# A change to a kernel

A Trainium2 kernel in raw Bass. Each change is traced through the code before it is run; then its result is given, and at the end why.

## The inputs

The reference program's inputs, by name, type and shape:

~~~text
x: float32 [128, 128, 128]
adj: float32 [128, 128, 128]
L0_gnn_W: float32 [128, 128]
L0_gnn_b: float32 [128]
L0_ffn_Wr: float32 [128, 8]
L0_ffn_br: float32 [8]
L0_ffn_ln_g: float32 [8, 128]
L0_ffn_ln_b: float32 [8, 128]
L0_ffn_W1: float32 [8, 128, 512]
L0_ffn_b1: float32 [8, 512]
L0_ffn_W2: float32 [8, 512, 128]
L0_ffn_b2: float32 [8, 128]
~~~

## The kernel

This version passes the check below. Parts that the changes do not touch are left out, as marked.

~~~python
# ... lines 1 to 4 stand in the diff
F32, F16, BF16 = mybir.dt.float32, mybir.dt.float16, mybir.dt.bfloat16
I32, U32, U8 = mybir.dt.int32, mybir.dt.uint32, mybir.dt.uint8
ALU = mybir.AluOpType
ACT = mybir.ActivationFunctionType
AX = mybir.AxisListType
P = 128
EPS = 1e-5
TINY = 1.2e-38
WSCALE = 64.0
GPU = 4
ACT_HI = 10
XN = 4
WB = 16
RING_A, RING_B = 6, 12
AHEAD = 9
HINTS, HINTS_LEFT = 6, 12
WEIGHTS_AT = 16512
def ge(eng, sem, count, most=None):
    if isinstance(count, int) and most is not None:
        count = min(count, most)
    if not isinstance(count, int) or count > 0:
        eng.wait_ge(sem, count)
# ... lines 27 to 46 left out
class Weights:
# ... lines 48 to 51 left out
        self.at, self.order, self.left, self.loaded, self.lists = {}, order, 0, 0, lists
    def load(self):
        flat = self.table[:, :, :].rearrange("o t n -> o (t n)")
        self.eng.load(self.regs, flat[0:1, 2 * self.loaded:2 * self.loaded + 4])
        self.loaded += 2
    def values(self, u):
        if u not in self.at:
            for k, reg in enumerate(self.regs):
                self.at.setdefault(u + k // 2, []).append(self.eng.snap(
                    reg, min_val=0, max_val=7 * self.stride, guaranteed_mod_val=0, out_of_modulus=256))
        return self.at[u]
    def ahead(self):
        for u, n, place in itertools.islice(self.order, HINTS):
# ... lines 65 to 67 left out
    def of(self, u, n, place):
        self.left -= 1
        return self.bytes[:, bass.ds(self.at[u][n] + 2 * place, 2 * P)].bitcast(F16)
# ... lines 71 to 77 left out
def gnn_moe(nc, x, adj, gnn_w, gnn_b, wr, br, ln_g, ln_b, w1, b1, w2, b2, out):
    B, N, D = out.shape
    E, _, H = w1.shape
    HJ = H // P
    TOKENS = B * N
    UNITS = B // GPU
# ... lines 84 to 117 stand in the diff
        ones_tw = sb("ones_tw", [P, P], F16)
        neg_half = sb("neg_half", [P, 4 * GPU])
        iota_e = sb("iota_e", [P, B, E], BF16)
        iota_lo = sb("iota_lo", [P, P, WB], F16)
# ... lines 122 to 124 left out
        round_base = sb("round_base", [P, ROUNDS])
# ... lines 126 to 129 left out
        gnn_v_in = sb("gnn_v_in", [P, P])
        wr_in = sb("wr_in", [P, E])
        wr_sb = sb("wr_sb", [P, LW])
        centre = sb("centre", [P, P])
# ... lines 134 to 160 stand in the diff
        xn = sb("xn", [P, XN, P])
        with ExitStack() as a:
            x_in = sb("x_in", [P, RING_A, GPU, P], where=a)
            adj_in = sb("adj_in", [P, RING_A, GPU, P], where=a)
# ... lines 165 to 181 left out
        slot_i = sb("slot_i", [P, B], I32)
        part_i = sb("part_i", [P, B], I32)
        q_h = sb("q_h", [P, B], F16)
# ... lines 185 to 193 stand in the diff
        sums = by_round[:, 0:ROUNDS * (LISTS + 1)].rearrange("p (n s) -> p n s", n=ROUNDS)
        based = onehot[:, :, :].rearrange("p q c -> p (q c)")[:, 0:ROUNDS * LISTS].rearrange(
# ... lines 196 to 206 stand in the diff
            hi_step = sb("hi_step", [P, 2, ACT_HI, LISTS + 1], F16, where=early)
            hi_ge = sb("hi_ge", [P, 2, LISTS + 1, DVE_HI], F16, where=early)
        tile_row = sb("tile_row", [P, RING_B, ROW])
        xh = sb("xh", [P, 3, P], F16)
        xl = sb("xl", [P, 3, P], F16)
        hid_h = sb("hid_h", [P, 3, 2, HJ, P], F16)
# ... lines 213 to 218 stand in the diff
        adj_ld = [sem(f"adj_ld{r}") for r in range(RING_A)]
# ... lines 220 to 226 stand in the diff
        prep_ps, prep_ok = sem("prep_ps"), sem("prep_ok")
        (stats1_ok, mv1_ok, stats2_ok, mv2_ok, z_ok, y_ok, adjT_ps, adjT_ok, dinv_ok, xs_ok, xd_ok,
         agg_ps, agg_ok, gnn_ps, relu_ok, x1_ok, scale_ok, x1T_ps, x1T_ok, lg_ps, lg_ok) = (sem("a_" + n) for n in (
             "stats1", "mv1", "stats2", "mv2", "z", "y", "adjT_ps", "adjT", "dinv", "xs", "xd",
             "agg_ps", "agg", "gnn_ps", "relu", "x1", "scale", "x1T_ps", "x1T", "lg_ps", "lg"))
        link, pool_link, gap_ok, exp_ok, share_ok, wab_ok, pairs_ok, count_ps, count_ok, total_ps, tiles_ok, tiles_ps = (
            sem("r_" + n) for n in ("link", "pool_link", "gap", "exp", "share", "wab", "pairs", "count_ps", "count",
                                    "total_ps", "tiles", "tiles_ps"))
        before_ok, base_ok, slot_ps = (sem("r_" + n) for n in ("before", "base", "slot_ps"))
        hot_eq, wide_ok = sem("r_hot_eq"), sem("r_wide")
        slot_ok, hot_ok, step_ok, acc_ps, acc_used, list_ok, table_ok = (sem("r_" + n) for n in (
            "slot", "hot", "step", "acc_ps", "acc_used", "list", "table"))
        w1h_ok, w1l_ok, w2h_ok, w2l_ok = (sem("w_" + n) for n in ("w1h", "w1l", "w2h", "w2l"))
        w2s_ok, b1_ok = sem("w_w2s"), sem("w_b1")
# ... lines 241 to 246 stand in the diff
        SMALL = 8
        LEAN = 10
        W_LOAD, W_STEP = UNITS - 1, UNITS + 2
        W1_BANK, W1_FREED = (0, 1, 2, 3, 2, 3, 0, 1), (0, 0, 0, 0, 3, 4, 1, 2)
        CONSTS, SEEDS = 14, 3
# ... lines 252 to 257 left out
        def _(sp):
            def step(t):
# ... lines 260 to 265 left out
                if t.active[STORE]:
                    u, m, r = t.unit(STORE)
                    ge(sp, x1_ok, u + 1)
                    sp.dma_start(pick(rows_u, u)[:, :, 0:D], x1[:, r]).then_inc(rows_st[r], 16)
# ... lines 270 to 273 left out
            def experts_weights(n):
                half = slice(n % 2 * (E // 2), (n % 2 + 1) * (E // 2))
                rows_of = slice(half.start * HJ, half.stop * HJ)
                if n < 2:
                    sp.dma_start(w1_f[:, half, :], w1.rearrange("e p h -> p e h")[:, half, :]).then_inc(w1_ld[n], 16)
# ... lines 279 to 294 stand in the diff
            pool.memset(centre[:, :], -1.0 / D).then_inc(wr_zero, 1)
            pool.memset(ident[:, :], 0.0).then_inc(ident_ok, 1)
            pool.wait_ge(ident_ok, 1)
            pool.affine_select(out=ident[:, :], in_=ident[:, :], compare_op=ALU.not_equal, fill=1.0, base=0,
                               pattern=[[-1, P]], channel_multiplier=1).then_inc(ident_ok, 1)
            pool.wait_ge(wr_zero, 2)
            pool.affine_select(out=centre[:, :], in_=centre[:, :], compare_op=ALU.not_equal, fill=1.0 - 1.0 / D, base=0,
                               pattern=[[-1, P]], channel_multiplier=1).then_inc(wr_zero, 1)
            pool.wait_ge(ident_ok, 2)
            pool.affine_select(out=lean[:, :], in_=ident[:, :], compare_op=ALU.not_equal, fill=-1.0, base=1 - P,
                               pattern=[[0, P]], channel_multiplier=1).then_inc(lean_ok, 1)
# ... lines 306 to 310 left out
            pool.affine_select(out=b1_row[0:E, :, P - 1], in_=b1_row[0:E, :, P - 1], compare_op=ALU.not_equal, fill=1.0,
                               base=0, pattern=[[-1, E]], channel_multiplier=1).then_inc(lean_ok, 1)
# ... lines 313 to 315 left out
            pool.affine_select(out=b1_row[32:32 + E, :, P - 1], in_=b1_row[32:32 + E, :, P - 1],
                               compare_op=ALU.not_equal, fill=1.0, base=0, pattern=[[-1, E]],
                               channel_multiplier=1).then_inc(lean_ok, 1)
# ... lines 319 to 322 left out
            pool.iota(iota_e[...], pattern=[[0, B], [1, E]], base=-E, channel_multiplier=0,
                      allow_small_or_imprecise_dtypes=True).then_inc(pool_ok, 1)
            pool.wait_ge(pool_ok, 2)
            def const(ins):
                ins.then_inc(consts, 1)
            def tables(t):
                if t == SEEDS:
                    pool.memset(before[:, :], 1.0).then_inc(filled, 1)
                    pool.memset(later[:, :], 1.0).then_inc(filled, 1)
                    pool.wait_ge(filled, 2)
                    pool.affine_select(out=before[:, :], in_=before[:, :], compare_op=ALU.is_gt, fill=0.0,
                                       base=0, pattern=[[1, P]], channel_multiplier=-1).then_inc(filled, 1)
                    pool.affine_select(out=later[:, :], in_=later[:, :], compare_op=ALU.is_gt, fill=0.0,
                                       base=0, pattern=[[1, B]], channel_multiplier=-1).then_inc(filled, 1)
                    pool.memset(ones_tw[:, :], 1.0).then_inc(filled, 1)
# ... lines 338 to 345 stand in the diff
                    const(pool.affine_select(out=before[:, :], in_=before[:, :], compare_op=ALU.not_equal, fill=-FAR,
                                             base=0, pattern=[[1, P]], channel_multiplier=-1))
                    const(pool.memset(ones_h[:, :], 1.0))
                    small_ones(((pair_no, [[1, PAIRS]], 0, 0), (low_no, [[1, P]], 0, 0)))
# ... lines 350 to 356 stand in the diff
                for ap, pattern, base, per_row in some:
# ... lines 358 to 364 stand in the diff
                    last = pool.memset(a_ends[:, a:a + 1], float(end))
                const(last)
            def high_biases():
# ... lines 368 to 370 left out
                pool.tensor_scalar(b1_hl[0:E, :], b1_in[0:E, :], WSCALE, None, ALU.mult).then_inc(b1_ok, 1)
                pool.wait_ge(b1_ok, 1)
                pool.tensor_scalar(b1_hl[32:32 + E, :], b1_in[32:32 + E, :], WSCALE, None, ALU.mult).then_inc(b1_ok, 1)
                pool.wait_ge(b1_ok, 2)
                pool.tensor_scalar(b2_h[32:33], b2_in[32:33], WSCALE, None, ALU.mult).then_inc(b2_ok, 1)
# ... lines 376 to 378 left out
            def step(t):
                if t.active[STAT1] or t.active[STAT2]:
                    u, m, r = t.unit(0)
                    cols = slice(0 if t.active[STAT1] else 2 * GPU, 4 * GPU if t.active[STAT2] else 2 * GPU)
# ... lines 383 to 398 left out
            for e in range(E):
                pool.wait_ge(w2s_ok, e + 1)
                pool.tensor_tensor(wts[:, e, W2L:W2L + H], w2_f[:, e, :], wts[:, e, W2H:W2H + H],
                                   ALU.subtract).then_inc(w2l_ok, 1)
            made = [0]
            def then(ins):
                made[0] += 1
                ins.then_inc(pool_link, 1)
                pool.wait_ge(pool_link, made[0])
            s = {n: t[:, :] for n, t in sm.items()}
            pool.wait_ge(share_ok, 1)
            then(pool.tensor_tensor(s["w2"], s["e"], s["w1"], ALU.mult))
            pool.tensor_tensor(s["t1"], s["first"], s["w1"], ALU.mult)
# ... lines 412 to 445 stand in the diff
                act.dma_start(dst, src).then_inc(loaded, 16)
            small(gnn_w_in[:, :], gnn_w, gnn_ld)
            small(gnn_b_col[:, :], gnn_b.rearrange("(d a) -> d a", a=1), gnn_ld)
# ... lines 449 to 520 left out
            for k in range(first, E):
                halves(k)
                some = slice((k - first) * PAIRS // (E - first), (k - first + 1) * PAIRS // (E - first))
# ... lines 524 to 532 left out
            act.activation(counts[:, :], bank[3][:, SCOLS:SCOLS + PAIRS], ACT.Copy).then_inc(count_ok, 1)
            act.activation(iota_lo[:, :, :], low_no[:, :].unsqueeze(2).to_broadcast([P, P, WB]), ACT.Copy).then_inc(wide_ok, 1)
            act.activation(iota_ge[:, :, :], iota_hi[:, :].unsqueeze(2).to_broadcast([P, LISTS + 1, DVE_HI]),
                           ACT.Copy).then_inc(wide_ok, 1)
            act.wait_ge(slot_ok, 1)
            for n in range(ROUNDS):
                for c in range(ACT_HI):
                    ge(act, acc_ps, WB * (n - 2) + c + 1)
                    act.activation(hi_step[:, n % 2, c], iota_hi[:, :], ACT.Sign,
                                   bias=sm["step_bias"][:, WB * n + c:WB * n + c + 1]).then_inc(step_ok, 1)
            act.activation(gelu_first[:, :], neg_half[0:1, 0:1], ACT.Gelu)
# ... lines 544 to 566 stand in the diff
            pe.wait_ge(ident_ok, 2)
            pe.wait_ge(gnn_sum, 3)
            pe.transpose(bank[3][:, 0:P], gnn_v_in[:, :], ident[:, :]).then_inc(prep_ps, 1)
# ... lines 570 to 572 left out
            pe.matmul(bank[4][:, 2 * E:3 * E], centre[:, :], wr_in[:, :], start=True, stop=True).then_inc(prep_ps, 1)
            def step(t):
# ... lines 575 to 581 left out
                if t.active[GNN]:
# ... lines 583 to 586 left out
                    for c in range(GPU):
                        cols = slice(c * P, (c + 1) * P)
# ... lines 589 to 656 left out
            for n in range(8):
                if n % 4 == 0:
                    pe.wait_ge(before_ok, n // 4 + 1)
                if n == 7:
                    inside_graph(n)
                to_slots(SLOT_BANK[n], ones_tw[:, :], from_before[:, graphs(n), :], stop=True).then_inc(slot_ps, 1)
            for n in range(ROUNDS):
                pe.wait_ge(acc_used, n + 1)
                pe.wait_ge(hot_ok, n + 1)
                for c in range(WB):
                    if c < ACT_HI:
                        pe.wait_ge(step_ok, ACT_HI * n + c + 1)
                    hi = hi_step[:, n % 2, c] if c < ACT_HI else hi_ge[:, n % 2, :, c - ACT_HI]
# ... lines 670 to 698 stand in the diff
                return last
            def turn(u):
                pe.wait_ge(xn_ok, u + 1)
                ge(pe, xl_ok, u - 1)
                pe.transpose(bank[4 + u % 2][:, 0:P], xn[:, u % XN], ident[:, :]).then_inc(xT_ps, 1)
            weights.load()
            for _ in range(3):
# ... lines 706 to 736 stand in the diff
        def _(dve):
            dve.wait_ge(gnn_ld, 32)
            dve.tensor_reduce(gnn_u[:, 0:1], gnn_w_in[:, :], AX.X, ALU.add).then_inc(gnn_sum, 1)
            dve.wait_ge(gnn_sum, 1)
            dve.tensor_scalar(gnn_u[:, 1:2], gnn_b_col[:, :], gnn_u[:, 0:1], 1.0 / D, ALU.subtract,
                              ALU.mult).then_inc(gnn_sum, 1)
# ... lines 743 to 824 left out
            def then(ins):
                made[0] += 1
                ins.then_inc(link, 1)
                dve.wait_ge(link, made[0])
# ... lines 829 to 878 left out
            dve.wait_ge(consts, CONSTS)
            dve.wait_ge(wide_ok, 1)
            dve.tensor_tensor(onehot[:, :, :], iota_q[:, :, :],
                              q_h[:, :].unsqueeze(1).to_broadcast([P, PAIRS, B]), ALU.is_equal).then_inc(pairs_ok, 1)
            dve.wait_ge(exp_ok, 1)
            then(dve.tensor_scalar(s["t2"], s["e"], WSCALE, WSCALE, ALU.mult, ALU.add))
            dve.reciprocal(s["w1"], s["t2"]).then_inc(share_ok, 1)
# ... lines 886 to 906 stand in the diff
                                         banks[:, SLOT_BANK[n]:SLOT_BANK[n] + 2, 0:SCOLS].rearrange(
                                             "p n (c q) -> p n c q", q=PAIRS), AX.X, ALU.min)
            then(last)
# ... lines 910 to 917 left out
            def hot(n):
                cols = slice(WB * n, WB * (n + 1))
# ... lines 920 to 927 left out
                dve.tensor_tensor(lo_hot[:, n % 2], lo_hot[:, n % 2],
                                  number[:, :].unsqueeze(1).to_broadcast([P, P, WB]), ALU.mult).then_inc(hot_ok, 1)
            def keep_sums(n):
                dve.wait_ge(acc_ps, WB * n + WB)
                dve.tensor_copy(sums[:, n, :], bank[3 + n % 2][:, 0:LISTS + 1]).then_inc(acc_used, 1)
            dve.wait_ge(wide_ok, 4)
            hot(0)
            for n in range(1, ROUNDS):
# ... lines 936 to 952 stand in the diff
            def numbers(some):
                nexts = slice(some.start + 1, some.stop + 1)
                then(dve.tensor_tensor(found[:, :, some], sums[:, :, nexts], sums[:, :, some], ALU.subtract))
                then(dve.scalar_tensor_tensor(based[:, :, some], found[:, :, some], 0.0,
                                              round_base[:, :].unsqueeze(2).to_broadcast([P, ROUNDS, some.stop - some.start]),
                                              ALU.is_gt, ALU.mult))
                then(dve.scalar_tensor_tensor(found[:, :, some], found[:, :, some], 0.5, based[:, :, some],
                                              ALU.mult, ALU.add))
# ... lines 961 to 970 stand in the diff
                dve.wait_ge(xh_ok, u + 1)
# ... lines 972 to 987 stand in the diff
                ge(dve, xT_ps, u - XN + 1)
                dve.tensor_scalar(xn[:, u % XN, 0:D - 1], tile_row[:, r, 0:D - 1], tile_row[:, r, D + 1:D + 2],
                                  tile_row[:, r, D:D + 1], ALU.subtract, ALU.mult).then_inc(xn_ok, 1)
# ... lines 991 to 1015 stand in the diff
    import concourse.bacc as bacc
    from concourse.bass_utils import run_bass_kernel_spmd
    nc = bacc.Bacc("TRN2", target_bir_lowering=False, num_devices=1)
# ... lines 1019 to 1028 left out
~~~

## The check

Each version is built for the chip and then run in the instruction-level simulator with its race detector on. The run must end, and the outputs must be finite and agree with the reference within bounds. A version can fail by a data race, a semaphore race, a deadlock, NaN or inf, wrong values, a read of memory that it has not written, or a refusal by the build. The simulator fills memory that was never written with NaN and refuses most reads of bytes that still belong to an earlier tile.

## Change 1, to the kernel above

~~~diff
--- before.py
+++ after.py
@@ -1,4 +1,5 @@
 import itertools
+import math
 from contextlib import ExitStack
 import concourse.bass as bass
 from concourse import mybir
@@ -84,34 +85,63 @@
     UW = GPU * P
     PAIRS = E * (E - 1) // 2
     TW = P
-    LISTS = (TOKENS + PAIRS * (TW - 1)) // TW
-    ROW = D + 4
-    PAD_ROW = TOKENS
+    LISTS = TOKENS // TW
+    EXTRAS = PAIRS - 1
+    HEAD = 6
+    TILES = LISTS + EXTRAS
+    ROW = D + 6
+    base_of = [sum(E - 1 - n for n in range(a)) for a in range(E)]
+    pair_of = [(a, b) for a in range(E) for b in range(a + 1, E)]
     ROUNDS = B // WB
     LW = 104
-    FIRST = AHEAD + 3
+    FIRST = HEAD
     DVE_HI = WB - ACT_HI
     FAR = 32768.0
-    LATE = 96
+    LATE, LATE_TOO = 96, 64
     SCOLS = PAIRS * (B // 8)
     W1H, W1L, W2H, W2L, B2 = 0, H, 2 * H, 3 * H, 4 * H
     WPE = 4 * H + D
-    assert N == P and D == P and B == P and H % TW == 0 and P < LISTS <= 2 * P
-    rows = nc.dram_tensor("token_rows", [TOKENS + 1, ROW], F32).ap()
+    assert N == P and D == P and B == P and H % TW == 0 and LISTS == P and TW == D
+    rows = nc.dram_tensor("token_rows", [TOKENS, ROW], F32).ap()
     x_u, adj_u = x, adj
-    rows_u = rows[0:TOKENS, :].rearrange("(u c n) f -> u n c f", c=GPU, n=P)
-    rows_c = rows[0:TOKENS, :].rearrange("(c n) f -> n c f", n=P)
+    rows_u = rows.rearrange("(u c n) f -> u n c f", c=GPU, n=P)
+    rows_c = rows.rearrange("(c n) f -> n c f", n=P)
     out_rows = out.rearrange("b n d -> (b n) d")
+    def list_of(u):
+        return u if u < HEAD else u - EXTRAS if u >= HEAD + EXTRAS else None
+    def extra_of(u):
+        return u - HEAD + 1 if HEAD <= u < HEAD + EXTRAS else None
+    def experts_of(u):
+        if extra_of(u) is None:
+            return (None, None)
+        a, b = pair_of[extra_of(u)]
+        return (a, b) if base_of[a] == extra_of(u) else (b,)
+    def places_of(u):
+        return len(experts_of(u))
+    def is_based(u):
+        return list_of(u) is not None and u >= HEAD
+    def based_until(u):
+        return sum(is_based(v) for v in range(u + 1))
+    def stored_until(u):
+        return sum(is_based(v) for v in range(u % RING_B, u + 1, RING_B))
     with ExitStack() as ctx:
         def sb(name, shape, dt=F32, where=ctx):
             return where.enter_context(nc.sbuf_tensor(name, shape, dt))
         def sem(name):
             return ctx.enter_context(nc.semaphore(name))
         wts = sb("wts", [P, E, WPE], F16)
+        extra = sb("extra", [P, LISTS * D])
+        taken = [0]
+        def shared(shape, dt=F32):
+            cols = math.prod(shape[1:]) // (1 if dt == F32 else 2)
+            ap = extra[0:shape[0], taken[0]:taken[0] + cols]
+            taken[0] += cols
+            ap = ap if dt == F32 else ap.bitcast(dt)
+            return ap if len(shape) == 2 else ap.rearrange("p (m n) -> p m n", m=shape[1])
         ident = sb("ident", [P, P])
-        lean = sb("lean", [P, P])
-        mix = sb("mix", [P, E, P])
-        b1_row = sb("b1_row", [40, E, P], F16)
+        lean = shared([P, P])
+        mix = shared([P, E, P])
+        b1_row = shared([40, E, P], F16)
         ones_2 = sb("ones_2", [P, P], F16)
         before = sb("before", [P, P], F16)
         ones_h = sb("ones_h", [P, P], F16)
@@ -134,27 +164,33 @@
         br_all = sb("br_all", [P, E])
         ln_in = sb("ln_in", [2 * E, P])
         lnT = sb("lnT", [P, 2 * E])
-        b2_in = sb("b2_in", [64, E, D])
-        b2_h = sb("b2_h", [64, E, D], F16)
-        w1_f = sb("w1_f", [P, E, H])
-        w2_f = sb("w2_f", [P, E, H])
-        b1_in = sb("b1_in", [40, H])
+        b2_in = shared([64, E, D])
+        b2_h = shared([64, E, D], F16)
+        w1_f = shared([P, E, H])
+        w2_f = shared([P, E, H])
+        b1_in = shared([40, H])
         b1_hl = sb("b1_hl", [40, H], F16)
         gelu_first = sb("gelu_first", [1, 1])
-        zero_row = sb("zero_row", [1, ROW])
-        iota_q = sb("iota_q", [P, PAIRS, B], F16)
+        iota_q = shared([P, PAIRS, B], F16)
         pair_no = sb("pair_no", [P, PAIRS], F16)
         later = sb("later", [P, B], F16)
         low_no = sb("low_no", [P, P], F16)
         graph_before = sb("graph_before", [P, B, PAIRS], F16)
-        iota_t = sb("iota_t", [P, 2])
+        iota_t = sb("iota_t", [P, 1])
+        pair_ab = sb("pair_ab", [P, 2, PAIRS])
         a_ends = sb("a_ends", [P, E - 1])
-        logits = sb("logits", [P, B, E])
+        logits = shared([P, B, E])
         list_i = sb("list_i", [P, LISTS], I32)
+        extra_i = sb("extra_i", [P, EXTRAS], I32)
+        extra_at = sb("extra_at", [1, PAIRS], I32)
+        pair_if = sb("pair_if", [P, 2, PAIRS])
+        list_hot = sb("list_hot", [P, PAIRS])
+        list_pair = sb("list_pair", [P, 2, LISTS])
         pe_at = sb("pe_at", [1, LISTS + 1, 2], I32)
-        scales = sb("scales", [P, B, 5])
-        wide = sb("r_wide", [P, B, E])
-        mask = sb("mask", [P, B, E], BF16)
+        scales = sb("scales", [P, B, 7])
+        wide = shared([P, B, E])
+        mask = shared([P, B, E], BF16)
+        assert taken[0] <= LISTS * D
         sm = {n: sb(f"r_{n}", [P, B]) for n in
               ("m1", "m2", "i0", "i1", "e", "w1", "w2", "first", "t1", "t2", "a", "b", "q",
                "t3", "slot", "lo", "hi", "step_bias")}
@@ -185,9 +221,14 @@
         onehot = sb("onehot", [P, PAIRS, B], F16)
         slots = sb("slots", [P, PAIRS, B])
         counts = sb("counts", [P, PAIRS], F16)
-        tiles_i = sb("tiles_i", [P, PAIRS], I32)
-        tiles_f = sb("tiles_f", [P, PAIRS])
-        tiles_end = sb("tiles_end", [P, PAIRS])
+        late_count = sb("late_count", [P, PAIRS], F16)
+        totals = sb("totals", [P, PAIRS])
+        ends = sb("ends", [P, PAIRS])
+        start_i = sb("start_i", [P, PAIRS], I32)
+        start_hi = sb("start_hi", [P, PAIRS], I32)
+        start_lo = sb("start_lo", [P, PAIRS], I32)
+        inside = sb("inside", [P, PAIRS])
+        list_at = sb("list_at", [P, PAIRS])
         lo_h = sb("lo_h", [P, B], F16)
         hi_h = sb("hi_h", [P, B], F16)
         by_round = slots[:, :, :].rearrange("p q c -> p (q c)")
@@ -196,11 +237,12 @@
             "p (n s) -> p n s", n=ROUNDS)
         found = by_round[:, ROUNDS * (LISTS + 1):ROUNDS * (2 * LISTS + 1)].rearrange("p (n s) -> p n s", n=ROUNDS)
         list_f = sb("list_f", [P, LISTS])
-        list_t = sb("list_t", [P, LISTS])
-        after = sb("after", [P, 2, PAIRS])
-        q_of = sb("q_of", [P, 2])
-        ta = sb("ta", [P, 2])
-        tb = sb("tb", [P, 2])
+        list_T = sb("list_T", [P, P])
+        after = sb("after", [P, PAIRS])
+        q_of = sb("q_of", [P, 1])
+        ta = sb("ta", [P, 1])
+        tb = sb("tb", [P, 1])
+        along = sb("along", [P, 3, P], F16)
         with ExitStack() as early:
             from_before = sb("from_before", [P, B, PAIRS], F16, where=early)
             lo_hot = sb("lo_hot", [P, 2, P, WB], F16, where=early)
@@ -213,6 +255,8 @@
         hid_l = sb("hid_l", [P, 3, 2, HJ, P], F16)
         part = sb("part", [P, 2, D])
         result = sb("result", [P, RING_B, D])
+        held = sb("held", [P, HEAD, D])
+        gates = sb("gates", [P, 8, 2])
         banks = ctx.enter_context(nc.psum_tensor("banks", [P, 8, 512], F32))
         bank = [banks[:, n, :] for n in range(8)]
         x_ld = [sem(f"x_ld{r}") for r in range(RING_A)]
@@ -220,7 +264,7 @@
         rows_st = [sem(f"rows_st{r}") for r in range(RING_A)]
         small_ld = sem("small_ld")
         w1_ld, w2_ld = ([sem(f"{n}_ld{half}") for half in range(2)] for n in ("w1", "w2"))
-        pad_st, wab_st = sem("pad_st"), sem("wab_st")
+        wab_st = sem("wab_st")
         filled, consts = sem("filled"), sem("consts")
         wr_zero, gnn_ld, gnn_sum = sem("wr_zero"), sem("gnn_ld"), sem("gnn_sum")
         ident_ok, pool_ok, lean_ok = sem("ident_ok"), sem("pool_ok"), sem("lean_ok")
@@ -241,6 +285,11 @@
         mix_ps, mix_ok, b2_ok = sem("w_mix_ps"), sem("w_mix"), sem("w_b2")
         row_ld = [sem(f"row_ld{r}") for r in range(RING_B)]
         out_st = [sem(f"out_st{r}") for r in range(RING_B)]
+        held_st, held_ok, zero_ok, base_row, gate_ok = (sem("b_" + n) for n in (
+            "held_st", "held", "zero", "base_row", "gate"))
+        lists_T_ps, lists_T_ok, extra_ps, extra_list, extra_ok = (sem("x_" + n) for n in (
+            "T_ps", "T", "ps", "list", "sum"))
+        pair_ok, at_ok = (sem("x_" + n) for n in ("pair", "at"))
         (xn_ok, xT_ps, xh_ok, xl_ok, z_ps, hh_ok, hid_ok, hl_ok, y_ps, part_ok, res_ok) = (sem("b_" + n) for n in (
             "xn", "xT_ps", "xh", "xl", "z_ps", "hh", "hid", "hl", "y_ps", "part", "res"))
         STAT1, XD, GNN, SUM, STAT2, TURN, LOGITS, STORE, SCALED = 0, 1, 2, 3, 5, 4, 5, 6, 7
@@ -279,16 +328,14 @@
                 else:
                     sp.dma_start(w2_cols[:, rows_of], w2_rows[:, rows_of]).then_inc(w2_ld[n % 2], 16)
             steps(sp, RING_A, UNITS, STORE, step)
-            sp.wait_ge(consts, CONSTS)
-            sp.dma_start(rows[TOKENS:TOKENS + 1, :], zero_row[:, :]).then_inc(pad_st, 16)
             sp.wait_ge(scale_ok, UNITS)
             sp.wait_ge(wab_ok, 1)
-            sp.dma_start(rows_c[:, :, D:ROW], scales[:, :, 1:5]).then_inc(wab_st, 16)
-            sp.wait_ge(pad_st, 16)
+            sp.dma_start(rows_c[:, :, D:ROW], scales[:, :, 1:7]).then_inc(wab_st, 16)
             sp.wait_ge(wab_st, 16)
             rows_left(sp)
-            for r in range(RING_B):
-                sp.wait_ge(out_st[r], 16 * ((LISTS - r + RING_B - 1) // RING_B))
+            sp.wait_ge(held_st, 16 * HEAD)
+            for u in range(TILES - RING_B, TILES):
+                sp.wait_ge(out_st[u % RING_B], 16 * stored_until(u))
         @block.gpsimd
         def _(pool):
             pool.memset(wr_sb[:, :], 0.0).then_inc(wr_zero, 1)
@@ -338,8 +385,11 @@
                 if t == SEEDS + 1:
                     pool.wait_ge(filled, 5)
                     pool.memset(later[:, LATE:LATE + 1], 1.0).then_inc(filled, 1)
-                    pool.wait_ge(filled, 6)
+                    pool.memset(later[:, LATE_TOO:LATE_TOO + 1], 1.0).then_inc(filled, 1)
+                    pool.wait_ge(filled, 7)
+                    pool.memset(later[LATE_TOO:LATE_TOO + 1, :], 1.0).then_inc(filled, 1)
                     const(pool.memset(later[LATE:LATE + 1, :], 1.0))
+                    pool.wait_ge(filled, 8)
                     pool.wait_ge(consts, 1)
                     const(pool.memset(ones_tw[LATE:LATE + 1, :], float(TW)))
                     pool.wait_ge(consts, 2)
@@ -350,7 +400,7 @@
                 if t == SEEDS + 2:
                     small_ones(((iota_hi, [[1, LISTS + 1]], -1, 0), (number[:, 0:ACT_HI], [[P, ACT_HI]], 1, 1),
                                 (number[:, ACT_HI:WB], [[2 * P, DVE_HI]], 2 * P * ACT_HI + 2, 2),
-                                (round_base, [[WB * P, ROUNDS]], 0, 0), (iota_t, [[P, 2]], 0, 1)))
+                                (round_base, [[WB * P, ROUNDS]], 0, 0), (iota_t, [[1, 1]], 0, P)))
                 if t == SEEDS + 3:
                     last_tables()
             def small_ones(some):
@@ -358,7 +408,10 @@
                     const(pool.iota(ap[...], pattern=pattern, base=base, channel_multiplier=per_row,
                                     allow_small_or_imprecise_dtypes=True))
             def last_tables():
-                const(pool.memset(zero_row[:, :], 0.0))
+                const(pool.iota(pair_ab[:, 1, :], pattern=[[1, PAIRS]], base=1, channel_multiplier=0,
+                                allow_small_or_imprecise_dtypes=True))
+                for a in range(E - 1):
+                    pool.memset(pair_ab[:, 0, base_of[a]:base_of[a + 1]], float(a + 1))
                 const(pool.memset(pe_at[:, :, :], 0))
                 for a in range(E - 1):
                     end = sum(E - 1 - n for n in range(a + 1))
@@ -412,34 +465,62 @@
             then(pool.tensor_tensor(s["t2"], s["first"], s["w2"], ALU.mult))
             pool.tensor_tensor(s["w1"], s["w1"], s["t1"], ALU.subtract)
             then(pool.tensor_tensor(s["w2"], s["w2"], s["t2"], ALU.subtract))
+            pool.tensor_copy(scales[:, :, 5], s["a"])
+            pool.tensor_copy(scales[:, :, 6], q_h[:, :])
             pool.tensor_tensor(scales[:, :, 3], s["w2"], s["t1"], ALU.add)
             pool.tensor_tensor(scales[:, :, 4], s["w1"], s["t2"], ALU.add).then_inc(wab_ok, 1)
+            pool.wait_ge(mix_ps, E)
+            pool.wait_ge(w2l_ok, E)
+            pool.wait_ge(pairs_ok, 1)
+            pool.wait_ge(b1_ok, 3)
+            pool.wait_ge(b2_ok, 3)
+            for n in range(4):
+                pool.memset(extra[:, n * (LISTS // 4) * D:(n + 1) * (LISTS // 4) * D], 0.0).then_inc(zero_ok, 1)
             pool.wait_ge(list_ok, 1)
             pool.wait_ge(wab_st, 16)
-            pool.wait_ge(pad_st, 16)
             rows_left(pool)
-            last_row_at, last_token = pool.to_reg(TOKENS), pool.to_reg(TOKENS - 1)
+            last_token = pool.to_reg(TOKENS - 1)
             def gather(u):
-                r, m = u % RING_B, u // RING_B
+                r = u % RING_B
+                if u == HEAD:
+                    pool.wait_ge(extra_list, 1)
                 ge(pool, res_ok, u - RING_B + 1)
+                at = list_i[:, list_of(u):list_of(u) + 1] if extra_of(u) is None else extra_i[:, u - HEAD:u - HEAD + 1]
                 pool.indirect_dma_start(
                     tile_row[:, r, :], None, rows[:, :],
-                    bass.IndirectOffsetOnAxis(ap=list_i[:, u:u + 1].bitcast(U32), axis=0),
-                    bounds_check=last_row_at, oob_is_err=False).then_inc(row_ld[r], 16)
-            def scatter(u):
-                r, m = u % RING_B, u // RING_B
-                pool.wait_ge(res_ok, u + 1)
+                    bass.IndirectOffsetOnAxis(ap=at.bitcast(U32), axis=0),
+                    bounds_check=last_token, oob_is_err=False).then_inc(row_ld[r], 16)
+            def to_out(n, row, stored):
                 pool.indirect_dma_start(
-                    out_rows, bass.IndirectOffsetOnAxis(ap=list_i[:, u:u + 1].bitcast(U32), axis=0),
-                    result[:, r, :], None,
-                    bounds_check=last_token, oob_is_err=False).then_inc(out_st[r], 16)
+                    out_rows, bass.IndirectOffsetOnAxis(ap=list_i[:, n:n + 1].bitcast(U32), axis=0),
+                    row, None, bounds_check=last_token, oob_is_err=False).then_inc(stored, 16)
+            def base(u):
+                r, n = u % RING_B, list_of(u)
+                if u == HEAD + EXTRAS:
+                    pool.wait_ge(zero_ok, 4)
+                    pool.wait_ge(res_ok, u)
+                pool.wait_ge(row_ld[r], 16 * (u // RING_B + 1))
+                ge(pool, out_st[r], 16 * (stored_until(u) - 1))
+                pool.tensor_tensor(result[:, r], tile_row[:, r, 0:D], extra[:, n * D:(n + 1) * D],
+                                   ALU.add).then_inc(base_row, 1)
+            def held_row(n):
+                pool.tensor_tensor(held[:, n], held[:, n], extra[:, n * D:(n + 1) * D], ALU.add).then_inc(held_ok, 1)
             for u in range(AHEAD):
                 gather(u)
-            pool.wait_ge(list_ok, 3)
-            for u in range(LISTS):
-                if u + AHEAD < LISTS:
+            for u in range(TILES):
+                r, n = u % RING_B, u - HEAD - EXTRAS
+                if u + AHEAD < TILES:
                     gather(u + AHEAD)
-                scatter(u)
+                if 0 <= n < HEAD:
+                    held_row(n)
+                if u + 2 < TILES and is_based(u + 2):
+                    base(u + 2)
+                if is_based(u):
+                    pool.wait_ge(res_ok, u + 1)
+                    to_out(list_of(u), result[:, r], out_st[r])
+                if 0 <= n < HEAD:
+                    pool.wait_ge(held_ok, n + 1)
+                    to_out(n, held[:, n], held_st)
         @block.scalar
         def _(act):
             def small(dst, src, loaded):
@@ -544,23 +625,29 @@
             act.wait_ge(tiles_ps, 1)
             act.wait_ge(consts, CONSTS)
             for n in range(2):
-                last = act.activation(pe_at[:, 0:LISTS, n], bank[0][0:1, 2 * n * P:2 * n * P + LISTS],
+                last = act.activation(pe_at[:, 0:LISTS, n], bank[0][0:1, (1 - n) * P:(2 - n) * P],
                                       ACT.Copy, scale=float(2 * WPE))
             last.then_inc(table_ok, 1)
+            act.activation(list_pair[:, :, :].rearrange("p n l -> p (n l)"), bank[0][:, P:3 * P], ACT.Copy).then_inc(
+                pair_ok, 1)
             def high_x(u):
                 act.wait_ge(xT_ps, u + 1)
                 ge(act, z_ps, u - 2)
                 act.activation(xh[:, u % 3], bank[4 + u % 2][:, 0:P], ACT.Copy).then_inc(xh_ok, 1)
             high_x(0)
             high_x(1)
-            for u in range(LISTS):
-                z = banks[:, 2 * (u % 2):2 * (u % 2) + 2, :].rearrange("p n (j t) -> p n j t", t=P)
+            for u in range(TILES):
+                k = places_of(u)
+                z = banks[:, 2 * (u % 2):2 * (u % 2) + k, :].rearrange("p n (j t) -> p n j t", t=P)
                 act.wait_ge(z_ps, u + 1)
                 ge(act, y_ps, u - 2)
-                act.activation(hid_h[:, u % 3], z, ACT.Gelu, scale=1.0 / WSCALE).then_inc(hh_ok, 1)
+                act.activation(hid_h[:, u % 3, 0:k], z, ACT.Gelu, scale=1.0 / WSCALE).then_inc(hh_ok, 1)
                 act.wait_ge(hh_ok, u + 1)
                 act.activation(z, z, ACT.Gelu, scale=1.0 / WSCALE).then_inc(hid_ok, 1)
-                if u + 2 < LISTS:
+                if u == 0:
+                    act.wait_ge(lists_T_ps, 1)
+                    act.activation(list_T[:, :], bank[7][:, 0:P], ACT.Copy).then_inc(lists_T_ok, 1)
+                if u + 2 < TILES:
                     high_x(u + 2)
         @block.tensor
         def _(pe):
@@ -670,29 +757,30 @@
                     pe.matmul(bank[3 + n % 2][:, 0:LISTS + 1], lo_hot[:, n % 2, :, c], hi,
                               start=(c == 0), stop=(c == WB - 1)).then_inc(acc_ps, 1)
             pe.wait_ge(tiles_ok, 2)
-            for n, t in enumerate((ta, tb)):
-                for col in range(2):
-                    last = pe.matmul(bank[0][0:1, (2 * n + col) * P:(2 * n + col + 1) * P], t[:, col:col + 1],
-                                     ident[:, :], start=True, stop=True)
-            last.then_inc(tiles_ps, 1)
+            pe.matmul(bank[0][:, 0:3 * P], ones_h[:, :], along[:, :, :].rearrange("p n l -> p (n l)"), start=True,
+                      stop=True).then_inc(tiles_ps, 1)
             pe.wait_ge(w1l_ok, E)
             pe.wait_ge(w2l_ok, E)
             pe.wait_ge(b2_ok, 3)
             pe.wait_ge(table_ok, 1)
             def places():
-                for u in range(LISTS + 2):
-                    if u < LISTS:
+                for u in range(TILES + 2):
+                    if u < TILES and list_of(u) is not None:
                         for n in range(2):
                             for j in range(HJ):
-                                yield u, n, W1H + j * P
-                                yield u, n, W1L + j * P
-                    if u >= 2:
+                                yield list_of(u), n, W1H + j * P
+                                yield list_of(u), n, W1L + j * P
+                    if u >= 2 and list_of(u - 2) is not None:
                         for n in range(2):
-                            yield u - 2, n, B2
+                            yield list_of(u - 2), n, B2
                             for j in range(HJ):
-                                yield u - 2, n, W2H + j * P
-                                yield u - 2, n, W2L + j * P
+                                yield list_of(u - 2), n, W2H + j * P
+                                yield list_of(u - 2), n, W2L + j * P
             weights = Weights(pe, pe_at, LISTS, wts, 2 * WPE, W2H, places())
+            def weight(u, n, place):
+                if list_of(u) is not None:
+                    return weights.of(list_of(u), n, place)
+                return wts[:, experts_of(u)[n], place:place + P]
             def mm(out, stationary, moving, start, stop):
                 last = pe.matmul(out, stationary, moving, start=start, stop=stop)
                 weights.used()
@@ -706,31 +794,38 @@
                 weights.ahead()
             turn(0)
             turn(1)
-            for u in range(LISTS + 2):
-                if u < LISTS:
+            for u in range(TILES + 2):
+                if u < TILES:
                     pe.wait_ge(xl_ok, u + 1)
                     ge(pe, hl_ok, u - 1)
-                    for n in range(2):
+                    for n in range(places_of(u)):
                         for j in range(HJ):
                             o = banks[:, 2 * (u % 2) + n, j * P:(j + 1) * P]
-                            high = weights.of(u, n, W1H + j * P)
+                            high = weight(u, n, W1H + j * P)
                             mm(o, high, xh[:, u % 3], True, False)
                             mm(o, high, xl[:, u % 3], False, False)
-                            last = mm(o, weights.of(u, n, W1L + j * P), xh[:, u % 3], False, True)
+                            last = mm(o, weight(u, n, W1L + j * P), xh[:, u % 3], False, True)
                     last.then_inc(z_ps, 1)
-                if u + 2 < LISTS:
+                if u == 0:
+                    pe.wait_ge(list_ok, 2)
+                    pe.transpose(bank[7][:, 0:P], list_f[:, :], ident[:, :]).then_inc(lists_T_ps, 1)
+                if u == 1:
+                    pe.wait_ge(lists_T_ok, 1)
+                    pe.matmul(bank[7][:, P:P + PAIRS], list_T[:, :], list_hot[:, :], start=True,
+                              stop=True).then_inc(extra_ps, 1)
+                if u + 2 < TILES:
                     turn(u + 2)
                 if u >= 2:
                     v = u - 2
                     pe.wait_ge(hl_ok, v + 1)
                     ge(pe, res_ok, v - 1)
-                    for n in range(2):
+                    for n in range(places_of(v)):
                         o = bank[6 + v % 2][:, n * D:(n + 1) * D]
-                        mm(o, ones_2[:, :], weights.of(v, n, B2), True, False)
+                        mm(o, ones_2[:, :], weight(v, n, B2), True, False)
                         for j in range(HJ):
-                            high = weights.of(v, n, W2H + j * P)
+                            high = weight(v, n, W2H + j * P)
                             mm(o, hid_h[:, v % 3, n, j], high, False, False)
-                            mm(o, hid_h[:, v % 3, n, j], weights.of(v, n, W2L + j * P), False, False)
+                            mm(o, hid_h[:, v % 3, n, j], weight(v, n, W2L + j * P), False, False)
                             last = mm(o, hid_l[:, v % 3, n, j], high, False, j == HJ - 1)
                     last.then_inc(y_ps, 1)
         @block.vector
@@ -886,21 +981,36 @@
             low_of_w1(6)
             low_of_w1(7)
             dve.wait_ge(total_ps, 1)
-            then(dve.tensor_scalar(tiles_i[:, :], bank[3][:, SCOLS + PAIRS:SCOLS + 2 * PAIRS], float(TW - 1), None,
-                                   ALU.add))
-            then(dve.tensor_scalar(tiles_i[:, :], tiles_i[:, :], TW.bit_length() - 1, None, ALU.logical_shift_right))
-            then(dve.tensor_copy(tiles_f[:, :], tiles_i[:, :]))
-            dve.tensor_tensor_scan(tiles_end[:, :], ones_h[:, 0:PAIRS], tiles_f[:, :], 0.0, ALU.mult,
+            then(dve.tensor_copy(totals[:, :], bank[3][:, SCOLS + PAIRS:SCOLS + 2 * PAIRS]))
+            dve.tensor_tensor_scan(ends[:, :], ones_h[:, 0:PAIRS], totals[:, :], 0.0, ALU.mult,
                                    ALU.add).then_inc(tiles_ok, 1)
             dve.wait_ge(tiles_ok, 1)
-            then(dve.tensor_tensor(counts[LATE:LATE + 1, :], tiles_end[LATE:LATE + 1, :], tiles_f[LATE:LATE + 1, :],
-                                   ALU.subtract))
+            dve.tensor_copy(late_count[LATE_TOO:LATE_TOO + 1, :], counts[LATE_TOO:LATE_TOO + 1, :])
+            then(dve.tensor_tensor(start_i[:, :], ends[:, :], totals[:, :], ALU.subtract))
+            dve.tensor_scalar(start_hi[:, :], start_i[:, :], TW.bit_length() - 1, None, ALU.logical_shift_right)
+            then(dve.tensor_scalar(start_lo[:, :], start_i[:, :], TW - 1, None, ALU.bitwise_and))
+            dve.tensor_copy(counts[LATE:LATE + 1, :], start_hi[LATE:LATE + 1, :])
+            then(dve.tensor_copy(counts[LATE_TOO:LATE_TOO + 1, :], start_lo[LATE_TOO:LATE_TOO + 1, :]))
             dve.wait_ge(wide_ok, 2)
             for half in range(2):
                 gs = slice(half * B // 2, (half + 1) * B // 2)
-                dve.tensor_tensor(from_before[:, gs, :], graph_before[:, gs, :],
-                                  counts[:, :].unsqueeze(1).to_broadcast([P, B // 2, PAIRS]),
-                                  ALU.mult).then_inc(before_ok, 1)
+                last = dve.tensor_tensor(from_before[:, gs, :], graph_before[:, gs, :],
+                                         counts[:, :].unsqueeze(1).to_broadcast([P, B // 2, PAIRS]), ALU.mult)
+                if half == 0:
+                    last.then_inc(before_ok, 1)
+            then(last)
+            dve.tensor_tensor(from_before[LATE_TOO:LATE_TOO + 1, LATE, :], counts[LATE_TOO:LATE_TOO + 1, :],
+                              late_count[LATE_TOO:LATE_TOO + 1, :], ALU.add).then_inc(before_ok, 1)
+            def extras_tables():
+                dve.tensor_scalar(inside[:, :], start_lo[:, :], 0.0, None, ALU.is_gt)
+                then(dve.tensor_tensor(list_at[:, :], start_i[:, :], start_lo[:, :], ALU.subtract))
+                dve.tensor_scalar(extra_at[:, :], list_at[0:1, :], float((LISTS - 1) * TW), None, ALU.min).then_inc(at_ok, 1)
+                dve.tensor_scalar(list_hot[:, :], list_at[:, :], float((LISTS - 1) * TW), iota_t[:, 0:1], ALU.min,
+                                  ALU.is_equal)
+                then(dve.tensor_tensor(pair_if[:, :, :], pair_ab[:, :, :],
+                                       inside[:, :].unsqueeze(1).to_broadcast([P, 2, PAIRS]), ALU.mult))
+                then(dve.tensor_scalar(pair_if[:, :, :], pair_if[:, :, :], -1.0, None, ALU.add))
+            extras_tables()
             for n in range(0, 8, 2):
                 dve.wait_ge(slot_ps, n + 2)
                 last = dve.tensor_reduce(s["slot"][:, n * (B // 8):(n + 2) * (B // 8)],
@@ -936,17 +1046,17 @@
                 hot(n)
                 keep_sums(n - 1)
             def tiles_experts():
-                then(dve.tensor_tensor(after[:, :, :], tiles_end[:, :].unsqueeze(1).to_broadcast([P, 2, PAIRS]),
-                                       iota_t[:, :].unsqueeze(2).to_broadcast([P, 2, PAIRS]), ALU.is_le))
-                then(dve.tensor_reduce(q_of[:, :], after[:, :, :], AX.X, ALU.add))
-                then(dve.tensor_scalar(q_of[:, :], q_of[:, :], float(PAIRS - 1), None, ALU.min))
-                then(dve.tensor_tensor(after[:, :, 0:E - 1], a_ends[:, :].unsqueeze(1).to_broadcast([P, 2, E - 1]),
-                                       q_of[:, :].unsqueeze(2).to_broadcast([P, 2, E - 1]), ALU.is_le))
-                then(dve.tensor_reduce(ta[:, :], after[:, :, 0:E - 1], AX.X, ALU.add))
+                then(dve.tensor_scalar(after[:, :], ends[:, :], iota_t[:, 0:1], None, ALU.is_le))
+                then(dve.tensor_reduce(q_of[:, :], after[:, :], AX.X, ALU.add))
+                then(dve.tensor_scalar(after[:, 0:E - 1], a_ends[:, :], q_of[:, 0:1], None, ALU.is_le))
+                then(dve.tensor_reduce(ta[:, :], after[:, 0:E - 1], AX.X, ALU.add))
                 then(dve.tensor_scalar(tb[:, :], ta[:, :], 0.5, -(E - 1.5), ALU.mult, ALU.add))
                 then(dve.tensor_tensor(tb[:, :], tb[:, :], ta[:, :], ALU.mult))
                 then(dve.tensor_tensor(tb[:, :], tb[:, :], q_of[:, :], ALU.add))
-                dve.tensor_scalar(tb[:, :], tb[:, :], 1.0, None, ALU.add).then_inc(tiles_ok, 1)
+                then(dve.tensor_scalar(tb[:, :], tb[:, :], 1.0, None, ALU.add))
+                for n, t in enumerate((tb, ta, q_of)):
+                    last = dve.tensor_scalar(along[:, n, :], ident[:, :], t[:, 0:1], None, ALU.mult)
+                last.then_inc(tiles_ok, 1)
             tiles_experts()
             keep_sums(ROUNDS - 1)
             dve.wait_ge(acc_used, 2 + ROUNDS)
@@ -961,10 +1071,7 @@
             def tokens(some):
                 then(dve.tensor_reduce(list_f[:, some], found[:, :, some].rearrange("p n s -> p s n"), AX.X,
                                        ALU.add))
-                then(dve.tensor_scalar(list_t[:, some], list_f[:, some], 0.0, float(PAD_ROW + 1), ALU.is_equal,
-                                       ALU.mult))
-                dve.scalar_tensor_tensor(list_i[:, some], list_f[:, some], -1.0, list_t[:, some], ALU.add,
-                                         ALU.add).then_inc(list_ok, 1)
+                dve.tensor_scalar(list_i[:, some], list_f[:, some], -1.0, None, ALU.add).then_inc(list_ok, 1)
             numbers(slice(0, FIRST))
             tokens(slice(0, FIRST))
             def low_x(u):
@@ -972,16 +1079,43 @@
                 ge(dve, z_ps, u - 2)
                 dve.tensor_tensor(xl[:, u % 3], bank[4 + u % 2][:, 0:P], xh[:, u % 3],
                                   ALU.subtract).then_inc(xl_ok, 1)
+            def gate(u):
+                r, n = u % RING_B, list_of(u)
+                own = list_pair[:, :, n:n + 1] if n is not None else pair_if[:, :, extra_of(u):extra_of(u) + 1]
+                for k in range(2):
+                    last = dve.scalar_tensor_tensor(gates[:, u % 8, k:k + 1], tile_row[:, r, D + 4 + k:D + 5 + k],
+                                                    own[:, k], tile_row[:, r, D + 2 + k:D + 3 + k], ALU.is_equal, ALU.mult)
+                last.then_inc(gate_ok, 1)
+            places = [dve.alloc_register(f"extra_at{n}") for n in range(3)]
+            extra_row, sums_made = {}, [0]
+            def extras_places(u):
+                j = extra_of(u)
+                if j is not None and j % 3 == 1:
+                    dve.load(places, extra_at[0:1, j:j + 3])
+                    for n, reg in enumerate(places):
+                        at = dve.snap(reg, min_val=0, max_val=(LISTS - 1) * D, guaranteed_mod_val=0, out_of_modulus=D)
+                        extra_row[u + n] = extra[:, bass.ds(at, D)]
             def combine(u):
-                r, m = u % RING_B, u // RING_B
-                y_n = [bank[6 + u % 2][:, n * D:(n + 1) * D] for n in range(2)]
+                r, n = u % RING_B, list_of(u)
+                y_n = [bank[6 + u % 2][:, k * D:(k + 1) * D] for k in range(2)]
+                g = [gates[:, u % 8, k:k + 1] for k in range(2)]
+                dve.wait_ge(gate_ok, u + 1)
+                if n is None:
+                    extras_places(u)
+                    onto, into = extra_row[u], extra_row[u]
+                    ge(dve, res_ok, u)
+                elif is_based(u):
+                    onto, into = result[:, r], result[:, r]
+                    dve.wait_ge(base_row, based_until(u))
+                else:
+                    onto, into = tile_row[:, r, 0:D], held[:, n]
                 dve.wait_ge(y_ps, u + 1)
-                dve.scalar_tensor_tensor(part[:, u % 2], y_n[0], tile_row[:, r, D + 2:D + 3],
-                                         tile_row[:, r, 0:D], ALU.mult, ALU.add).then_inc(part_ok, 1)
-                dve.wait_ge(part_ok, u + 1)
-                ge(dve, out_st[r], 16 * m)
-                dve.scalar_tensor_tensor(result[:, r], y_n[1], tile_row[:, r, D + 3:D + 4],
-                                         part[:, u % 2], ALU.mult, ALU.add).then_inc(res_ok, 1)
+                if places_of(u) == 2:
+                    dve.scalar_tensor_tensor(part[:, u % 2], y_n[0], g[0], onto, ALU.mult, ALU.add).then_inc(part_ok, 1)
+                    dve.wait_ge(part_ok, sum(places_of(v) == 2 for v in range(u + 1)))
+                    dve.scalar_tensor_tensor(into, y_n[1], g[1], part[:, u % 2], ALU.mult, ALU.add).then_inc(res_ok, 1)
+                else:
+                    dve.scalar_tensor_tensor(into, y_n[0], g[1], onto, ALU.mult, ALU.add).then_inc(res_ok, 1)
             def normal_x(u):
                 r = u % RING_B
                 dve.wait_ge(row_ld[r], 16 * (u // RING_B + 1))
@@ -991,25 +1125,34 @@
             numbers(slice(FIRST, LISTS))
             normal_x(0)
             normal_x(1)
-            tokens(slice(FIRST, LISTS // 2))
+            tokens(slice(FIRST, LISTS))
             low_x(0)
             low_x(1)
-            tokens(slice(LISTS // 2, LISTS))
             normal_x(2)
             normal_x(3)
-            for u in range(LISTS):
-                z_u = banks[:, 2 * (u % 2):2 * (u % 2) + 2, :].rearrange("p n (j t) -> p n j t", t=P)
+            dve.wait_ge(pair_ok, 1)
+            dve.wait_ge(at_ok, 1)
+            for u in range(TILES):
+                k = places_of(u)
+                z_u = banks[:, 2 * (u % 2):2 * (u % 2) + k, :].rearrange("p n (j t) -> p n j t", t=P)
+                if u == 1:
+                    dve.wait_ge(extra_ps, 1)
+                    dve.tensor_scalar(extra_i[:, :], bank[7][:, P + 1:P + PAIRS], -1.0, None,
+                                      ALU.add).then_inc(extra_list, 1)
+                if u == HEAD:
+                    dve.wait_ge(zero_ok, 4)
                 dve.wait_ge(hid_ok, u + 1)
                 ge(dve, y_ps, u - 2)
-                dve.tensor_tensor(hid_l[:, u % 3], z_u, hid_h[:, u % 3], ALU.subtract).then_inc(hl_ok, 1)
-                if u + 2 < LISTS:
+                dve.tensor_tensor(hid_l[:, u % 3, 0:k], z_u, hid_h[:, u % 3, 0:k], ALU.subtract).then_inc(hl_ok, 1)
+                if u + 2 < TILES:
                     low_x(u + 2)
-                if u + XN < LISTS:
+                if u + XN < TILES:
                     normal_x(u + XN)
+                gate(u)
                 if u >= 2:
                     combine(u - 2)
-            combine(LISTS - 2)
-            combine(LISTS - 1)
+            combine(TILES - 2)
+            combine(TILES - 1)
 def kernel(x, adj, L0_gnn_W, L0_gnn_b, L0_ffn_Wr, L0_ffn_br, L0_ffn_ln_g, L0_ffn_ln_b, L0_ffn_W1,
            L0_ffn_b1, L0_ffn_W2, L0_ffn_b2):
     import numpy as np
~~~

### Trace

1. The diff, in order.
   - Constants: LISTS becomes TOKENS // TW = 128. With PAIRS = 28, EXTRAS = 27, HEAD = 6, TILES = 155, ROW = 134. The pad row goes.
   - Twelve setup buffers move into `extra` [128, 16384] F32 through `shared`.
   - New: pair_ab, pair_if, list_hot, list_pair, list_T, along, held, gates. scales gets 7 columns.
   - Semaphores: pad_st goes; held_st, held_ok, zero_ok, base_row, gate_ok, the x_ group, pair_ok and at_ok come.
   - SP: pad DMA and waits go; final waits change.
   - Pool: `later` rows, iota_t, pair_ab, zeroing of `extra`, gather/base/held/scatter loop.
   - Act: pe_at from bank 0, list_pair, list_T, variable k.
   - PE: one broadcast matmul in bank 0, list transpose in bank 7, extras' weights.
   - DVE: starts instead of tile ends, extras tables, gates, combine.

2. Does `extra` hold its tenants? HJ = 4 (a 512-column bank split by 128), so H = 512. In F32 columns: lean 128, mix 1024, b1_row 512, b2_in 1024, b2_h 512, w1_f 4096, w2_f 4096, b1_in 512, iota_q 1792, logits 1024, wide 1024, mask 512. The sum is 16256, and `assert taken[0] <= LISTS * D` allows 16384. Net SBUF growth is a few KiB (held 3072 bytes, scales and list_pair 1024 each); the whole total cannot be formed here.

3. Can the zeroing overwrite a tenant in use? Pool waits `mix_ps` E, `w2l_ok` E, `pairs_ok` 1, `b1_ok` 3, `b2_ok` 3. iota_q is last read by the onehot op that raises pairs_ok. logits, wide and mask feed q_h, which is earlier on DVE. w2_f is read for the low halves under w2l_ok. DVE's low_of_w1(6) and (7) come after pairs_ok: do they read w1_f? W1_BANK and W1_FREED indicate PSUM banks as their source, with w1_f consumed by the matmuls behind mix_ps. The bodies are left out; no printed line contradicts the waits.

4. Const counts: last_tables replaces one counted memset by one counted iota, and the seven pair_ab fills precede later counted Pool work, so 14 holds. In tables, filled goes 5, 6, 7, a wait for 7, row 64 makes 8, and 8 is waited for before ones_tw. Every `later` overlap is ordered.

5. Are start offsets right with two late graphs? Graph 96 is last and 64 second last. Row 96 carries start_hi with weight 128, row 64 carries start_lo with weight 1, so every column receives the start. Column 96 also needs graph 64's true count: `from_before[LATE_TOO..., LATE, :]` = start_lo + late_count, at most 255, exact in F16. That write follows `then(last)` and raises before_ok to 2, which PE awaits at n = 4. late_count is copied before counts[64] is overwritten, with link waits between. It closes.

6. Do experts and gates cover each token once? A list uses pair q_of at position 128*l, with iota_t = 128*p. Extra j (1 to 27) covers the list where pair j starts inside; otherwise `inside` = 0 makes pair_if -1 and the gate zero. The a expert is added only at j = base_of[a], matched by column D+4 (a); the b expert by D+5 (q). Tokens sharing the list's a get it from the list tile, so none is doubled. A trailing empty pair starts at 16384, start_lo 0, clamped to list 127 with gate 0. It closes.

7. Bank 0: along is (tb, ta, q_of), so columns 128:256 are ta and 0:128 tb; pe_at with `(1 - n) * P` takes ta then tb, and list_pair takes ta, q. The output is 384 columns, inside one bank. list_pair's read comes after table_ok: can PE's first z matmul overwrite bank 0? PE first needs xl_ok 1, which needs xh_ok 1 from high_x(0), issued on Act after list_pair. The Trainium skill's PSUM page states strict FIFO for ScalarE's queue, so this read is ordered.

8. Bank 7: PE transposes at u = 0 after list_ok 2; Act copies; PE waits lists_T_ok at u = 1 and writes columns 128 to 155. DVE reads columns 129 to 155 at u = 1. The first y in bank 7 is v = 1, issued at u = 3 after hl_ok 2, and DVE raises that after the read. The Trainium skill's PSUM rule against two engines on one bank and quadrant is met.

9. Does the startup circle? Pool gathers 0 to 5 after list_ok 1 and stops at 6 for extra_list. DVE needs rows 0 to 3 before the loop, row 4 at u = 0, then awaits extra_ps. PE gets there with xl_ok 2, raised before the loop, and Act copies list_T before high_x(2). Row 5 is already gathered; row 6 is first needed at u = 2. No cycle.

10. The turn to based lists: base(33) runs at Pool trip 31 and waits res_ok 33. combine(32) runs at DVE trip 34, needing rows up to 38; gather 38 is issued at trip 29. At trip 31 gather 40 needs only res_ok 29. combine(33) at DVE trip 35 awaits base_row 1. Middle, u = 60: base(62) precedes waiting for res_ok 61, and rows through 68 were gathered at trip 59. Last, u = 154: base(154) ran at trip 152, no gather remains. It advances.

11. Buffer reuse: gather(u+12) waits res_ok u+1, after combine(u), which waited on base_row; tile_row is free. base waits out_st for the prior based tile of its slot: for 33 the count is 0, for 45 it is 16. held_row follows base(33) on Pool, hence all extras; scatter waits held_ok. held_st has one final wait of 96.

12. Extras: loads at j = 1, 4, ..., 25 take three words each, ending at 28. Values are multiples of 128 up to 16256, so ds ends at 16384. `ge(dve, res_ok, u)` orders successive sums in one list, and zero_ok 4 is awaited at u = 6, before combine(6). extra_at is guarded by at_ok. part_ok counts only two-place tiles.

13. Weights: places() yields lists 0 to 5, then 6 from u = 33, in the order of `weights.of` calls; extras use static wts slices. The load guard past list 127 is in left-out lines. Operands are legal: Pool touches only SBUF; DVE takes one PSUM tensor per op.

14. Weighing: no printed line yields a fault. The riskiest new access is the zeroing of `extra` over setup buffers, closed by the five waits before the memsets, with left-out readers the residual risk, then SBUF space. The forecast is a pass.

Verdict before the run: it passes the check (chance of passing: 75 in 100).

### Result

The version passed the check. It also gave the right result on a Trainium2 chip.

## Why change 1 passed

A near version failed with a data race:

~~~text
PsumBankConflict: PSUM bank conflict (core 0): PE WRITE(banks) and the earlier Activation READ(banks) both use PSUM bank 5, partitions 0-31, and nothing orders them: the earlier instruction is Activation instruction #496 and engine PE is only synchronized with Activation instructions through #495.
Prior Instruction I-2225 : ACT Activation wait:S[b_xT_ps]>=2 out=[dt.float16@xh_set+128:[[384, 128], [1, 128]]] in=[dt.float32@banks_set+2560:[[4096, 128], [1, 128]], 0, 1, 0] func=ActivationFunctionType.Copy  update:S[b_xh]++1
[cut]
~~~

From that version to this one:

~~~diff
--- before.py
+++ after.py
@@ -647,5 +647,5 @@
                 if u == 0:
                     act.wait_ge(lists_T_ps, 1)
-                    act.activation(list_T[:, :], bank[5][:, 2 * P:3 * P], ACT.Copy).then_inc(lists_T_ok, 1)
+                    act.activation(list_T[:, :], bank[7][:, 0:P], ACT.Copy).then_inc(lists_T_ok, 1)
                 if u + 2 < TILES:
                     high_x(u + 2)
@@ -809,8 +809,8 @@
                 if u == 0:
                     pe.wait_ge(list_ok, 2)
-                    pe.transpose(bank[5][:, 2 * P:3 * P], list_f[:, :], ident[:, :]).then_inc(lists_T_ps, 1)
+                    pe.transpose(bank[7][:, 0:P], list_f[:, :], ident[:, :]).then_inc(lists_T_ps, 1)
                 if u == 1:
                     pe.wait_ge(lists_T_ok, 1)
-                    pe.matmul(bank[5][:, 3 * P:3 * P + PAIRS], list_T[:, :], list_hot[:, :], start=True,
+                    pe.matmul(bank[7][:, P:P + PAIRS], list_T[:, :], list_hot[:, :], start=True,
                               stop=True).then_inc(extra_ps, 1)
                 if u + 2 < TILES:
@@ -1138,5 +1138,5 @@
                 if u == 1:
                     dve.wait_ge(extra_ps, 1)
-                    dve.tensor_scalar(extra_i[:, :], bank[5][:, 3 * P + 1:3 * P + PAIRS], -1.0, None,
+                    dve.tensor_scalar(extra_i[:, :], bank[7][:, P + 1:P + PAIRS], -1.0, None,
                                       ALU.add).then_inc(extra_list, 1)
                 if u == HEAD:
~~~

The place that could most easily break is the PSUM bank for the list transpose that PE issues at `u == 0`. By then PE has only passed `pe.wait_ge(xl_ok, u + 1)`, that is `xl_ok` 1, which carries `xh_ok` 1 and so `high_x(0)`. `list_ok` 2 adds nothing for Activation's reads, since DVE issues `low_x(0)` and `low_x(1)` after `tokens(slice(FIRST, LISTS))`.

The near version put the transpose in bank 5. The Activation named, waiting for `b_xT_ps` 2 and reading `banks_set+2560` (5 × 512), is `high_x(1)`, #496; PE was ordered only through #495. The message does not print the PE instruction; it is the transpose, the only PE write to bank 5 after `turn(1)`, for which #496 waits, and before `xl_ok` 2 at `u == 1`, which orders #496. Other columns do not help: the Trainium skill's PSUM page makes the collision one of bank and quadrant.

`pe.transpose(bank[7][:, 0:P], ...)` avoids this. Bank 7 then passes from PE to Activation by `lists_T_ps`, back by `lists_T_ok`, and to DVE by `extra_ps`. Its first `y`, `v = 1`, waits for `hl_ok` 2, which DVE raises after reading `extra_i`'s source. The chip run gave the right result.

The trace in hindsight. Step 8 follows bank 7 from the transpose to the first `y`, through `lists_T_ok` and `hl_ok` 2. Step 7 used the same chain, `xl_ok` 1 to `xh_ok` 1 to `high_x(0)`, which is as far as PE was ordered in the near version.

The sums recount: 16256 of 16384 columns, 155 tiles, `stored_until(45)` of 2, held total 96. Step 14 ranked the zeroing of `extra` as riskiest, where the near run failed on the bank. Step 3 rested on left-out readers of the setup buffers, step 13 on the left-out load guard, and step 2 left the SBUF total open; the build and run settle these for this version.

To carry over. When a change places a one-off transpose in a PSUM bank, list every other engine's reads and writes of that bank × quadrant, whatever the columns, and check that the waits PE has passed cover the last of each engine's, not just the one before.
